# A change to a kernel

A Trainium2 kernel in Tile. Each change is traced through the code before it is run; then its result is given, and at the end why.

## The inputs

From the reference program:

~~~python
kernel_name = 'mk_gnn_resnorm_d1_gnn_r8_f15b8b'
def setup_inputs(seed: int=0):
    np.random.seed(seed)
    _w = jnp.asarray
    def _rec_inputs():
        import jax
        import jax.numpy as jnp
        _gk = jax.random.key(seed)
        x = -0.0002117 + 1 * jax.random.normal(jax.random.fold_in(_gk, 1), (6250, 256), jnp.float32)
        src = jax.random.randint(jax.random.fold_in(_gk, 2), (100000,), 0, 6250, jnp.int32)
        dst = jnp.minimum((6250 * jax.random.uniform(jax.random.fold_in(_gk, 3), (100000,)) ** 2.0).astype(jnp.int32), 49999)
        _o = jnp.argsort(dst, stable=True)
        src = src[_o]
        dst = dst[_o]
        return (x, src, dst)
    x, src, dst = _rec_inputs()
    def _L0_gnn_setup():
        import jax, jax.numpy as jnp
        import numpy as np
        N_NODES = 12500
        N_EDGES = 200000
        NFEAT, NHID, NCLASS = (256, 512, 256)
        def _init_params(key):
            ks = jax.random.split(key, 8)
            s = 0.02
            p = {'W1a': jax.random.normal(ks[0], (NFEAT, NHID), jnp.float32) * s, 'b1a': jnp.zeros((NHID,), jnp.float32), 'W1b': jax.random.normal(ks[1], (NHID, NHID), jnp.float32) * s, 'b1b': jnp.zeros((NHID,), jnp.float32), 'W2a': jax.random.normal(ks[2], (NHID, NHID), jnp.float32) * s, 'b2a': jnp.zeros((NHID,), jnp.float32), 'W2b': jax.random.normal(ks[3], (NHID, NCLASS), jnp.float32) * s, 'b2b': jnp.zeros((NCLASS,), jnp.float32), 'eps1': jnp.zeros((), jnp.float32), 'eps2': jnp.zeros((), jnp.float32)}
            return p
        def _gin_agg(h, src, dst, eps, n_nodes):
            agg = jax.ops.segment_sum(h[src], dst, num_segments=n_nodes)
            return (1.0 + eps) * h + agg
        key = jax.random.key(seed)
        kx, ke, kp = jax.random.split(key, 3)
        x = jax.random.normal(kx, (N_NODES, NFEAT), jnp.float32)
        edge_index = jax.random.randint(ke, (2, N_EDGES), 0, N_NODES, jnp.int64)
        inp = {'x': x, 'edge_index': edge_index}
        inp.update(_init_params(kp))
        return inp
    _L0_gnn_all = _L0_gnn_setup()
    _L0_gnn_in = {k: v for k, v in _L0_gnn_all.items() if k in ('W1a', 'b1a', 'W1b', 'b1b', 'W2a', 'b2a', 'W2b', 'b2b', 'eps1', 'eps2')}
    del _L0_gnn_all
    return {'x': x, 'src': src, 'dst': dst, 'L0_gnn_W1a': _L0_gnn_in['W1a'], 'L0_gnn_b1a': _L0_gnn_in['b1a'], 'L0_gnn_W1b': _L0_gnn_in['W1b'], 'L0_gnn_b1b': _L0_gnn_in['b1b'], 'L0_gnn_W2a': _L0_gnn_in['W2a'], 'L0_gnn_b2a': _L0_gnn_in['b2a'], 'L0_gnn_W2b': _L0_gnn_in['W2b'], 'L0_gnn_b2b': _L0_gnn_in['b2b'], 'L0_gnn_eps1': _L0_gnn_in['eps1'], 'L0_gnn_eps2': _L0_gnn_in['eps2']}
~~~

## The kernel

This version passes the check below. Parts that the changes do not touch are left out, as marked.

~~~python
import heapq
import math
from contextlib import ExitStack
import concourse.bass as bass
import concourse.tile as tile
from concourse import mybir
from concourse.masks import make_identity
from concourse._compat import with_exitstack
F32 = mybir.dt.float32
I32 = mybir.dt.int32
F32R = mybir.dt.float32r
AF = mybir.ActivationFunctionType
ALU = mybir.AluOpType
AX = mybir.AxisListType
P = 128
EPS_LN = 1e-5
GRP = 20
PARTS = 4
SLOTS = 32
BURST = 4
PIECES = 6
THIRDS = 3
EARLY = 2
HEAVY = (10, 8)
BAND = 16
W = 11
WHOLE = 10
NARROW = 4
RANGE = 4
SOONER = 2
PAIR = 2
PASSED = (2, 4, 4)
BATCH = 4
PACES = (1.15, 1.4)
STEP = 0.6
ADD = 0.5
AHEAD = 4
ACCS = (6, 8)
LAG = 10
LEAST = 4
BLOCKS = 2
BANKS = 8
BANK = 512
SPREAD = 3.0
SPLITS = 2
TILES = 2
SIGMAS = 5.0
FEWER = 4.0
EXACT = 32
PASS = 0.00042
PRODUCT = 0.000475
SYNC = mybir.DependencyInfo(mybir.DependencyClass.Sync, mybir.DependencyReason.DATA)
NACC = 4
GGRP = 6
BLK = 512
def deviation(e, E):
    return SIGMAS * math.sqrt(max(e, 1) * max(1.0 - e / E, 0.0)) + 24
def span(N, E, e, n, sigmas, extra=0):
    per = E * E / (2.0 * N * e)
    root = (sigmas + math.sqrt(sigmas * sigmas + 4 * n)) / 2
    return root * root / per + 1 + extra
def counted(N, E, tiles):
    def node(e):
        return N * min((e + deviation(e, E)) / E, 1.0) ** 2
    total = 0
    while (
        node((total + PARTS) * P) < tiles * P
        and span(N, E, (total + PARTS) * P, P, FEWER) <= W
    ):
        total += PARTS
    def cost(n, w):
        columns = -(-N // P) * w
        return (0.22 * (1 + (w > WHOLE)) + columns / 960) / n + columns / 3840 + columns / 2400
    taken, at = [], 0
    while at < total:
        n, w = min(
            (
                (n, w) for n in (8, 4, 2, 1) for w in range(NARROW, WHOLE + 1)
                if at + n <= total and span(N, E, (at + n) * P, n * P, SIGMAS) <= w
            ),
            key=lambda k: cost(*k),
            default=(1, WHOLE if span(N, E, (at + 1) * P, P, FEWER) <= WHOLE else W),
        )
        if taken and taken[-1][2:] == (n, w):
            taken[-1] = (taken[-1][0], at + n, n, w)
        else:
            taken.append((at, at + n, n, w))
        at += n
    return total, taken
def steps(N, E, taken, tiles):
    def reached(c):
        return N * min((c * P + deviation(c * P, E)) / E, 1.0) ** 2
    todo = sorted(((c, n, w) for a, b, n, w in taken for c in range(a, b, n)), reverse=True)
    end = [
        max(i for i, (c, n, _) in enumerate(todo) if reached(c + n) >= t * P) for t in range(tiles)
    ]
    passes, t = [], tiles
    for n in PASSED:
        passes.append(tuple(range(t - 1, t - n - 1, -1)))
        t -= n
    return todo, end, passes
def bounds(N, E, todo, end):
    low, high = {}, {}
    fine = todo[end[1]][0]
    for c, n, _ in todo:
        z = fine if c >= fine else 0
        a, b = z + (c - z) // BAND * BAND, z - (z - c - n) // BAND * BAND
        b = min(b, fine) if c < fine else b
        low[c] = int(N * max((a * P - deviation(a * P, E)) / E, 0.0) ** 2)
        top = next((t for t, e in enumerate(end) if c >= todo[e][0] and (t + 1 == len(end) or c < todo[end[t + 1]][0])))
        high[c] = min(int(N * min((b * P + deviation(b * P, E)) / E, 1.0) ** 2), (top + 1) * P - 1)
    return low, high
def places(N, E, c, chunks):
    def node(e, side):
        return N * min(max((e + side * deviation(e, E)) / E, 0.0), 1.0) ** 2
    groups, lo, hi = [], [], []
    while c < chunks:
        n = min(GRP, -(-(chunks - c) // PARTS) * PARTS)
        while n > PARTS and (
            span(N, E, (c + n) * P, n // PARTS * P, SPREAD, 1) > SLOTS
            or span(N, E, (c + n) * P, n * P, SPREAD, 1) > P
        ):
            n -= PARTS
        groups.append((c, n // PARTS))
        lo.append(int(node(c * P, -1)) // P)
        c += n
        hi.append(min(int(node(c * P, 1)), N - 1) // P)
    return groups, lo, hi
def spread(groups, N, E, work, dense):
    chunks = [min(PARTS * h, -(-E // P) - c) for c, h in groups]
    per = [
        dense * N / P * (min((c + n) * P / E, 1.0) ** 2 - (c * P / E) ** 2) / n
        for (c, h), n in zip(groups, chunks)
    ]
    low, high = 0.0, max(per) + work / sum(chunks)
    for _ in range(60):
        level = (low + high) / 2
        if sum(n * max(level - p, 0.0) for n, p in zip(chunks, per)) < work:
            low = level
        else:
            high = level
    return [max(high - p, 0.0) for p in per]
NEXT = (0.03, 0.0)
LINK = {"PE": 0.4, "DVE": 0.2, "ACT": 0.3}
GATHERS = (1.28, 1.265)
LANDINGS = (14.0, 10.0)
LOAD = 6.0
LANDED = 2.5
SUMS = 0.00172
TURN = 0.1
JOIN = (1, 3)
SIDE = 4
MERGE = 0.1
SOWN = 60.0
FETCH = (10.0, 60.0)
PACED = 2.0
LINK_IN = 1.20
SPACED = 6.0
SPLIT = 50.0
ZEROS = 5
RAWS = 2
BEGAN = 4.5
ENDING = (4, 3)
BEGINS = (0.0, -40.0)
FREES = (20.0, -4.0)
FILL = (0.2, 0.2)
FILLED = ((500.0, 2000.0), (-4.0, 30.0), (580.0, 2000.0))
def dve(n):
    return 0.085 + 0.00105 * n
def act(n):
    return 0.12 + 0.00083 * n
class Event:
    def __init__(self, plan):
        self.plan, self.done, self.waiting = plan, False, []
    def set(self):
        self.done = True
        for w in self.waiting:
            self.plan.at(self.plan.now, self.plan.step, w)
        self.waiting = []
class Count(Event):
    def __init__(self, plan):
        super().__init__(plan)
        self.done, self.n = True, 0
    def more(self, n=1):
        self.n += n
        self.done = not self.n
    def less(self):
        self.plan.then(self.one)
    def one(self):
        self.n -= 1
        if not self.n:
            self.set()
class Token:
    def __init__(self, room, number):
        self.room, self.number, self.users, self.over = room, number, 1, False
        self.tile = room.make() if room.make else None
    def release(self):
        self.room.plan.then(self.room.back, self)
    def used(self):
        self.users -= 1
        if not self.users:
            self.release()
class Room:
    make = None
    def __init__(self, plan, size, turns=True):
        self.plan, self.size, self.turns = plan, size, turns
        self.given, self.waiting, self.left = [], [], list(range(size))
    def free(self):
        if not self.turns:
            return bool(self.left)
        return len(self.given) < self.size or self.given[-self.size].over
    def take(self):
        if not self.turns:
            return Token(self, self.left.pop(0))
        token = Token(self, len(self.given))
# ... lines 216 to 225 left out
class Plan:
    def __init__(self, now, free, between):
        self.now = self.ending = now
        self.between = between
        self.free = dict(free)
# ... lines 231 to 250 left out
    def take(self, process, ask):
        while ask:
# ... lines 253 to 266 left out
            elif kind == "rest":
# ... lines 268 to 306 left out
):
    nc = tc.nc
    N, D = x.shape
    E = src.shape[0]
# ... lines 311 to 314 left out
    NC, taken = counted(N, E, HEAVY[0])
    STEPS, END, PASSES = steps(N, E, taken, HEAVY[0])
# ... lines 317 to 320 left out
    NC2 = counted(N, E, HEAVY[1])[0]
    assert NC2 <= NC and HEAVY[1] <= HEAVY[0]
# ... lines 323 to 325 left out
    SAME = HEAVY[0] == HEAVY[1]
    assert SAME or lo[BEGIN[0]] >= HEAVY[1]
    NCP = groups[-1][0] + PARTS * groups[-1][1]
    runs = []
    for g, (c, h) in enumerate(groups):
        if g and groups[g - 1][1] == h:
            runs[-1][1] = g + 1
        else:
            runs.append([g, g + 1])
    KM = max(h - l for l, h in zip(lo, hi)) + 1
    PAD = N
    ROWS = -(-(N + 1 + P) // P) * P
    const = ctx.enter_context(tc.tile_pool(name="const", bufs=1))
    dram = ctx.enter_context(tc.tile_pool(name="dram", bufs=1, space=bass.MemoryType.DRAM))
    h1 = dram.tile([N, H], F32, name="h1")
    order = ctx.enter_context(ExitStack())
    order.enter_context(tc.manual_schedule())
    srcs = const.tile([P, NCP], I32, name="srcs")
    slot = const.tile([P, NCP], mybir.dt.float16, name="slot")
    low = const.tile([P, NC], mybir.dt.float16, name="low")
    spot = const.tile([P, NC], F32, name="spot")
    dst_turned = dram.tile([P, NCP], F32, name="dst_turned")
    full = E // P
    rest = E - full * P
    real = full + (rest > 0)
    COLUMNS = -(-NT * W // 4) * 4
    ident = const.tile([P, P], F32, name="ident")
    make_identity(nc, ident)
    nc.gpsimd.memset(srcs[:, full:], 0)
    iota = const.tile([P, P], F32, name="iota")
    nc.gpsimd.iota(iota, pattern=[[1, P]], base=0, channel_multiplier=0,
                   allow_small_or_imprecise_dtypes=True)
    part = const.tile([P, 1], F32, name="part")
    nc.gpsimd.iota(part, pattern=[[0, 1]], base=0, channel_multiplier=1,
                   allow_small_or_imprecise_dtypes=True)
    parti = const.tile([P, 1], I32, name="parti")
    part32 = const.tile([P, 1], F32, name="part32")
    numbers = const.tile([P, COLUMNS], mybir.dt.float16, name="numbers")
    nc.gpsimd.iota(numbers, pattern=[[1, COLUMNS]], base=0, channel_multiplier=0,
                   allow_small_or_imprecise_dtypes=True)
    members = {}
    for g, (c0, h) in enumerate(groups):
        members[g] = [
            (c0 + b * h + i, b) for i in range(h) for b in range(PARTS) if c0 + b * h + i < NCH
        ]
    def turn_order(number):
        down = list(reversed(range(BEGIN[number - 1], NG)))
        if number == 1:
            down[-2:] = reversed(down[-2:])
        return down
    turns_of = {number: turn_order(number) for number in (1, 2)}
    pieces = {
        number: [
            (g, members[g][i : i + BURST])
            for g in turns_of[number] for i in range(0, len(members[g]), BURST)
        ]
        for number in (1, 2)
    }
    early = const.tile([P, PIECES * BURST * D], F32, name="early")
    gathered = {}
    last_sum = {}
    def gather(number, i, table, width, *places):
        if i >= len(pieces[number]):
            return
        n = PIECES // len(places)
        rows_ = places[i % PIECES // n][:, i % n * BURST * width : (i % n + 1) * BURST * width]
        rows_ = rows_.rearrange("p (c d) -> p c d", d=width)
        reads = [
            nc.gpsimd.indirect_dma_start(
                out=rows_[:, j, :], out_offset=None, in_=table,
                in_offset=bass.IndirectOffsetOnAxis(ap=srcs[:, c : c + 1], axis=0),
            )
            for j, (c, b) in enumerate(pieces[number][i][1])
        ]
        if i - PIECES in last_sum:
            together(reads[0], [last_sum[i - PIECES]])
        return rows_, reads
    def together(first, others):
        for o in others:
            tc.add_manual_dep(first.ins, o.ins.name, SYNC, reason="together")
    assert KD * H == KH * D
    wide_w = const.tile([P, KH, H], F32, name="wide_w")
    narrow_w = const.tile([P, KD * H], F32, name="narrow_w")
    w1a_s, w1b_s = narrow_w.rearrange("p (k f) -> p k f", k=KD), wide_w
    w2a_s, w2b_s = wide_w, narrow_w.rearrange("p (k f) -> p k f", k=KH)
    b2b_s = const.tile([P, D], F32, name="b2b_s")
    mask = const.tile([P, KM, NG], F32, name="mask")
    home = const.tile([P, NG], F32, name="home")
    flag = const.tile([1, 1], I32, name="flag")
    start = const.tile([1, NC], I32, name="start")
    zero = const.tile([P, 1], F32, name="zero")
    b1b_s = const.tile([P, H], F32, name="b1b_s")
    eyes = const.tile([P, 2, P], F32R, name="eyes")
    e1 = const.tile([P, 2], F32, name="e1")
    b1a_s = const.tile([P, KH], F32, name="b1a_s")
    b2a_s = const.tile([P, KH], F32, name="b2a_s")
    lneps = const.tile([P, 1], F32, name="lneps")
    wide_of = const.tile([P, NC], mybir.dt.float16, name="wide_of")
    near, lowest = spot, mask[:, 1, :]
    headi, basei = home.bitcast(I32), mask[:, 0, :].bitcast(I32)
    with tc.tile_pool(name="prep", bufs=1) as prep, tc.tile_pool(
        name="prepp", bufs=1, space=bass.MemoryType.PSUM
    ) as prepp:
        dstf = prep.tile([P, NCP], F32, name="dstf")
        F16 = mybir.dt.float16
        nc.vector.memset(zero, 0.0)
        nc.vector.memset(lneps, EPS_LN)
        HALF = THIRDS * P
        halves = full // HALF
        tail = NCH - halves * HALF
        assert 0 < tail <= P and 0 < full - halves * HALF <= tail
        assert all(c >= halves * HALF for i in range(EARLY) for c, _ in pieces[1][i][1])
        def raw_tail(a, queue, name):
            raw = prep.tile([P, P], I32, name=name)
            c0 = halves * HALF
            nc.vector.memset(raw, 0)
            queue.dma_start(
                raw[: full - c0], a[c0 * P : full * P].rearrange("(c e) -> c e", e=P)
            )
            if rest:
                queue.dma_start(
                    raw[full - c0 : tail, :rest], a[full * P :].rearrange("(c e) -> c e", c=1)
                )
            return raw
        def raw_half(a, queue, k, raw):
            return queue.dma_start(
                raw, a[k * HALF * P : (k + 1) * HALF * P].rearrange("(q j e) -> q j e", j=THIRDS, e=P)
            )
        src_tail = raw_tail(src, nc.sync, "src_tail")
        dst_raw = [
            prep.tile([P, THIRDS, P], I32, name=f"dst_raw{k}") for k in range(halves)
        ]
        for k in range(halves):
            raw_half(dst, nc.scalar, k, dst_raw[k])
        dst_tail = raw_tail(dst, nc.sync, "dst_tail")
        warm = prep.tile([P, 1], F32, name="warm")
        nc.scalar.copy(warm, zero)
        if NCH < NCP:
            nc.vector.memset(dstf[:, NCH:], 0.0)
        first = prep.tile([P, P], F32, name="first")
# ... lines 466 to 480 left out
        assert ends[0] == 0 and (HEAVY[0] == HEAVY[1] or ends[HEAVY[1]] >= NC2)
        tops = [0] * NCP
        for t in range(HEAVY[0]):
# ... lines 484 to 598 left out
        nc.vector.tensor_scalar(
            beyond, numbers[:, : NCP - full], float(P), part, op0=ALU.mult, op1=ALU.add
        )
        nc.vector.tensor_scalar(
            beyond, beyond, float(rest), float(SLOTS), op0=ALU.is_ge, op1=ALU.mult
# ... lines 604 to 645 left out
        for each, n in ((True, SLOTS), (False, P)):
# ... lines 647 to 649 left out
            violated(
                lambda v: beside(
                    lambda to, f, d: add_compare(
                        to, f, float(n - 1), d, op0=ALU.add, op1=ALU.is_lt
# ... lines 654 to 669 left out
        for i, (width, v) in enumerate(checks):
# ... lines 671 to 674 left out
            if width > nf:
                nc.tensor.matmul(
                    fp[:, :1], ones[:rest], v[:rest, nf:], start=False, stop=False
# ... lines 678 to 680 left out
        nc.vector.tensor_scalar(e1, e1, 1.0, None, op0=ALU.add)
        fsum = prep.tile([1, 1], F32, name="fsum")
        nc.vector.tensor_reduce(fsum, fp[:, :nf], axis=AX.X, op=ALU.add)
        nc.vector.tensor_copy(flag, fsum)
    def first_weights():
        for to, of, n in ((w1a_s, w1a, 1), (w1b_s, w1b, 1)):
            of = of.rearrange("(k p) f -> p k f", p=P)
            for k in range(0, of.shape[1], n):
                nc.sync.dma_start(to[:, k : k + n, :], of[:, k : k + n, :])
                yield ("rest", PACED)
# ... lines 691 to 693 left out
        yield ("rest", PACED)
        nc.sync.dma_start(b1b_s, b1b.partition_broadcast(P))
        nc.sync.dma_start(b2b_s, b2b.partition_broadcast(P))
    def second_weights():
        for to, of, n in ((w2a_s, w2a, 1), (w2b_s, w2b, 2)):
            of = of.rearrange("(k p) f -> p k f", p=P)
            for k in range(0, KH, n):
                nc.sync.dma_start(to[:, k : k + n, :], of[:, k : k + n, :])
                yield ("rest", SPACED)
# ... lines 703 to 727 left out
    def ordered(ctx):
# ... lines 729 to 738 left out
        kept = [range(1)] + [
            range(max(1, min(ts)), min(HEAVY[1], max(ts) + 1)) for ts in reversed(PASSES)
        ]
        kept = [ts for ts in kept if len(ts)]
        assert [t for ts in kept for t in ts] == list(range(HEAVY[1]))
# ... lines 744 to 750 left out
        at = sides.tile([P, NT, -(-(HEAVY[0] * P + UNDER - BASE) // 4) * 4], U8, name="at")
# ... lines 752 to 765 left out
        def layer(number, ctx, table, width, scale, wa, ba, wb, bias, wide):
            tiles = HEAVY[number - 1]
# ... lines 768 to 824 left out
            acc = {}
            ready = {t: Event(plan) for t in range(NT)}
            written = {t: Event(plan) for t in range(NT)}
            def settle(t):
                b = block_of[t]
                need[b] -= 1
                if not need[b]:
                    plan.then(plan.start, dense(b))
            places = [early]
            if not once:
                late = keep.tile([P, PIECES * BURST * D], F32, name="late")
                places.append(late)
            arrived = {}
            pool_free = BEGAN if once else 0.0
            def fetch_rows(i):
                nonlocal pool_free
                if i < len(pieces[number]):
                    if not (once and i < PIECES):
                        gathered[i] = gather(number, i, table, width, *places)
                        pool_free = max(pool_free, plan.ending)
                    pool_free += GATHERS[number - 1] * len(pieces[number][i][1])
                    arrived[i] = Event(plan)
                    plan.at(pool_free + LANDINGS[number - 1], arrived[i].set)
            sel_one = Tiles(keep, [P, 2 * PARTS, SLOTS], F32, "sel1", 3)
            sel_many = Tiles(keep, [P, PARTS * max(h for _, h in groups), SLOTS], F32, "sel", 2)
            to_room = Tiles(keep, [P, 2, P], F32R, "to", 5)
            split_room = Tiles(
                keep, [P, 2, 2 * width if once else width], F32R, "split", SPLITS if once else 3
            )
            zt_room = Tiles(keep, [P, kk, TILES * P], F32, "zt", 2)
            ht_room = Tiles(keep, [P, KH, TILES * P], F32, "ht", 2)
            if once:
                h_room = Tiles(keep, [P, H], F32, "h1r", 3)
            acc_room = Tiles(keep if once else loan, [P, TILES, width], F32, "acc", ACCS[number - 1])
            if not once:
                r_room = Tiles(loan, [P, TILES, D], F32, "r", 2)
                mv_room = Tiles(loan, [P, TILES, 2], F32, "mv", 2)
                st_room = Tiles(loan, [P, 6], F32, "st", 3)
                sd_room = Tiles(loan, [P, TILES], F32, "sd", 2)
                rs_room = Tiles(loan, [P, TILES], F32, "rs", 2)
            def seeding(bs, want):
                for b in bs:
                    ts = blocks[b]
                    if want and b in want:
                        yield ("until", want[b])
                    token = yield ("get", acc_room, 0)
                    a = token.tile
                    n = sum(rows(t) == P for t in ts)
                    if n:
                        nc.sync.dma_start(
                            a[:, :n, :],
                            table[ts[0] * P : (ts[0] + n) * P, :].rearrange("(k p) d -> p k d", p=P),
                        )
                    if n < len(ts):
                        m = rows(ts[n])
                        in_parts(nc.sync, a[:m, n, :], table[N - m : N, :])
                        in_parts(nc.sync, a[m:, n, :], table[N - P : N - m, :])
                    plan.start(scaling(b, token))
            held = {}
            link_free = FREES[0] if once else 0.0
            def scaling(b, token):
                nonlocal link_free
                ts = blocks[b]
                a = token.tile
                if once:
                    link_free = max(link_free, plan.now) + LINK_IN
                    yield ("rest", max(LOAD, link_free + LANDED - plan.now))
                else:
                    yield ("rest", LOAD)
                yield ("on", "ACT", act(len(ts) * width), 2 if once else 4)
                nc.scalar.activation(a[:, : len(ts), :], a[:, : len(ts), :], AF.Copy, scale=scale)
                held[b] = token
                for i, t in enumerate(ts):
                    acc[t] = a[:, i, :]
                    plan.then(ready[t].set)
                settle(ts[0])
            def homes():
                of = scratch.tile.rearrange("p a b -> p (a b)").bitcast(I32)
                above, within, turn_ = (of[:, i * NG : (i + 1) * NG] for i in range(3))
                nc.vector.tensor_scalar(above, headi, 5, None, op0=ALU.arith_shift_right)
                nc.vector.tensor_scalar(within, headi, SLOTS - 1, None, op0=ALU.bitwise_and)
                nc.vector.scalar_tensor_tensor(
                    turn_, within, part32, above, op0=ALU.is_gt, op1=ALU.add
                )
                nc.vector.tensor_scalar(above, turn_, PARTS - 1, None, op0=ALU.bitwise_and)
                nc.vector.tensor_scalar(home, above, float(SLOTS), part32, op0=ALU.mult, op1=ALU.add)
            def numbering():
                yield ("on", "DVE", 1.3, 0)
                flat = scratch.tile.rearrange("p a b -> p (a b)")
                of = flat.bitcast(I32)
                tb, wb_ = (of[:, i * NG : (i + 1) * NG] for i in range(2))
                own = flat[:, 2 * NG : 3 * NG]
                nc.vector.tensor_scalar(tb, basei, 7, None, op0=ALU.arith_shift_right)
                nc.vector.tensor_scalar(wb_, basei, P - 1, None, op0=ALU.bitwise_and)
                nc.vector.scalar_tensor_tensor(own, wb_, part, tb, op0=ALU.is_gt, op1=ALU.add)
                nc.vector.scalar_tensor_tensor(
                    own, lowest, -1.0 / P, own, op0=ALU.mult, op1=ALU.add
                )
                for k in range(KM):
                    nc.vector.tensor_scalar(mask[:, k, :], own, float(k), None, op0=ALU.is_equal)
                masked.set()
                yield ("on", "DVE", 2.2, 0)
                si, sf = of[:, :NC], flat[:, NC : 2 * NC]
                nc.vector.tensor_scalar(si, srcs[:, :NC], P - 1, None, op0=ALU.bitwise_and)
                nc.vector.tensor_copy(low, si)
                nc.vector.tensor_scalar(si, srcs[:, :NC], 7, None, op0=ALU.arith_shift_right)
                nc.vector.scalar_tensor_tensor(
                    sf, si, 1.0, wide_of, op0=ALU.add, op1=ALU.mult
                )
                nc.vector.scalar_tensor_tensor(
                    spot, sf, -1.0, near, op0=ALU.add, op1=ALU.subtract
                )
                plan.then(spotted.set)
                scratch.release()
            masked, spotted = Event(plan), Event(plan)
            if not once:
                masked.set()
            selected = {g: Event(plan) for g in order}
            sels = {}
            def eyeing():
                yield ("on", "ACT", act(P), 1)
                nc.scalar.activation(eyes[:, 0, :], ident, AF.Copy, scale=scale)
                yield ("on", "DVE", dve(P), 1)
                nc.vector.scalar_tensor_tensor(
                    eyes[:, 1, :], ident, scale, eyes[:, 0, :], op0=ALU.mult, op1=ALU.subtract
                )
            def selecting():
                for at_, g in enumerate(order):
                    if g in sels:
                        continue
                    c0, h = groups[g]
                    gs = [g]
                    if (
                        h == 1 and order[at_ + 1 : at_ + 2] == [g - 1] and groups[g - 1][1] == 1
                        and len(members[g - 1]) == PARTS
                    ):
                        gs.insert(0, g - 1)
# ... lines 962 to 1036 left out
            def merge(gs, shared):
# ... lines 1038 to 1070 left out
                for i, (g, to, used, _) in enumerate(gs):
                    for t in reach(g):
                        yield ("until", ready[t])
                        yield ("on", "DVE", dve(width), 1)
                        nc.vector.scalar_tensor_tensor(
                            acc[t], pu[:, i * width : (i + 1) * width], mask[:, t - lo[g], g : g + 1],
                            acc[t], op0=ALU.mult, op1=ALU.add,
# ... lines 1078 to 1080 left out
            def filling(begin, end):
                yield ("rest", begin - plan.now)
                token = yield ("get", banks, 2)
                while unfinished and plan.now < end:
# ... lines 1085 to 1089 left out
                    yield ("rest", FILL[1])
                token.release()
            unfinished = set(range(len(blocks)))
            def dense(b):
# ... lines 1094 to 1127 left out
                for o in range(0, 0 if b in direct else len(ts), at_once):
# ... lines 1129 to 1139 left out
                    def turned(token=token, o=o, some=some):
# ... lines 1141 to 1145 left out
                        if product:
                            a = first + o * P
                            nc.vector.tensor_tensor(
# ... lines 1149 to 1151 left out
                                op=ALU.add,
# ... lines 1153 to 1202 left out
                for i, t in enumerate(ts):
# ... lines 1204 to 1213 left out
                    def finish(token=token, i=i, t=t, m=m, po=po, todo=todo):
                        if once:
# ... lines 1216 to 1218 left out
                            nc.vector.tensor_tensor(h[:m], po[:m], b1b_s[:m], op=ALU.add)
# ... lines 1220 to 1227 left out
                        else:
# ... lines 1229 to 1231 left out
                            nc.vector.tensor_tensor(y[:m], po[:m], y[:m], op=ALU.add)
                            nc.vector.tensor_tensor(y[:m], y[:m], bias[:m], op=ALU.add)
# ... lines 1234 to 1256 left out
                        )
                        if m < P:
                            in_parts(nc.sync, out[t * P : N, :], r[:m, i, :])
                    if whole:
                        nc.sync.dma_start(
                            out[ts[0] * P : (ts[0] + whole) * P, :].rearrange("(k p) d -> p k d", p=P),
                            r[:, :whole, :],
                        )
                    for token in (r_token, mv_token, sd_token, rs_token):
                        token.release()
                    unfinished.discard(b)
            def whole_rows(ks):
                return min(len(ks), N // P - ks[0])
            def in_rows(ks, to, of):
                for a, b in beside_rows(ks, to, of):
                    in_parts(nc.sync, a, b)
            def out_rows(ks, to, of):
                for a, b in beside_rows(ks, of, to):
                    in_parts(nc.sync, b, a)
            def beside_rows(ks, tile_, table_):
                n = whole_rows(ks)
                some = []
                if n:
                    some.append((
                        tile_[:, :n],
                        table_[ks[0] * P : (ks[0] + n) * P].rearrange("(k p) d -> p k d", p=P),
                    ))
                if n < len(ks):
                    some.append((tile_[: rows(ks[n]), n], table_[ks[n] * P : N]))
                return some
            cf_room = Tiles(loan, [P, max(PASSED) * P], F32R, "cf", 3) if once else Views(views["cfs"])
            def halving(ks, xr, upper, width, first, todo):
                whole = xr.bitcast(F32)
                for j, k in enumerate(ks):
                    m = rows(k)
                    token = yield ("get", banks, first - 1)
                    yield ("on", "ACT", 2 * act(width), first)
                    nc.scalar.copy(upper[:m, j, :], whole[:m, j, :])
                    nc.scalar.copy(bank[token.number][:m, :width], whole[:m, j, :])
                    def lower(j=j, m=m, token=token):
                        yield ("on", "DVE", dve(width), first)
                        nc.vector.tensor_tensor(
                            xr[:m, j, :], bank[token.number][:m, :width], upper[:m, j, :],
                            op=ALU.subtract,
                        )
                        token.release()
                        todo.less()
                    todo.more()
                    plan.then(plan.start, lower())
            if once:
                raw_room = Tiles(loan, [P, PAIR, width], F32, "raw", RAWS)
                scratch = ht_room.take()
            def second_products():
                xr_room, upper_room = Views(views["xr"]), Views(views["upper"])
                ci_rooms = [Views(views[f"ci{ts[0]}_"]) for ts in kept]
                sown_room = Tiles(loan, [P, TILES, width], F32, "sown", 1)
                rs = range_order
                halved = {r: Event(plan) for r in rs}
                turned = {(r, t): Event(plan) for r in rs for t in heavy}
                factors = {}
                halves_of = {}
                copied = {t: Event(plan) for t in heavy}
                def rows_of():
                    for i, r in enumerate(rs):
                        ks = ranges[r]
                        xr_token = yield ("get", xr_room, 0)
                        xr = xr_token.tile
                        if i >= SOONER:
                            in_rows(ks, xr.bitcast(F32), table)
                            yield ("rest", LOAD + 3.0)
                        upper_token = yield ("get", upper_room, 0)
                        halves_of[r] = xr_token, upper_token
                        if i >= SOONER:
                            todo = Count(plan)
                            yield from halving(ks, xr, upper_token.tile, width, 3, todo)
                            yield ("until", todo)
                        plan.then(halved[r].set)
                def counts_of():
                    for r in rs:
                        n = len(ranges[r])
                        for ts, room, of in zip(kept, ci_rooms, counts):
                            token = yield ("get", room, 0)
                            token.users = len(ts)
                            ci = token.tile
                            nc.sync.dma_start(ci[:, :n, :], of[:, ranges[r][0] : ranges[r][0] + n, :])
                            for i, t in enumerate(ts):
                                plan.start(converting(r, t, n, token, i * P))
                order_ = [Event(plan) for _ in range(len(rs) * tiles + 1)]
                order_[0].set()
                def converting(r, t, n, token, a):
                    i = rs.index(r) * tiles + t
                    yield ("rest", LOAD)
                    yield ("until", order_[i])
                    cf_token = yield ("get", cf_room, 0)
                    yield ("on", "ACT", act(n * P), 3)
                    nc.scalar.copy(cf_token.tile[:, :n, :], token.tile[:, :n, a : a + P])
                    factors[r, t] = cf_token
                    token.used()
                    order_[i + 1].set()
                    plan.then(turned[r, t].set)
                def taking(token, t):
                    yield ("until", given[t])
                    if t in copied and not copied[t].done and t not in started:
                        started.add(t)
                        yield ("on", "ACT", act(width), 1)
                        nc.scalar.copy(acc[t], bank[token.number][:, :width])
                        plan.then(copied[t].set)
                    else:
                        yield ("until", copied[t])
                        yield ("on", "DVE", dve(width), 2)
                        nc.vector.tensor_tensor(
                            acc[t], bank[token.number][:, :width], acc[t], op=ALU.add
                        )
                    settle(t)
                    token.release()
                started = set()
                given = {t: Event(plan) for t in heavy}
                def giving():
                    for b in range(len(blocks)):
                        if blocks[b][0] < tiles:
                            token = yield ("get", acc_room, 0)
                            held[b] = token
                            for i, t in enumerate(blocks[b]):
                                acc[t] = token.tile[:, i, :]
                                given[t].set()
                    plan.start(sowing())
                def sowing():
                    yield ("rest", SOWN)
                    for b, ts in enumerate(blocks):
                        if ts[0] < tiles:
                            for t in ts:
                                yield ("until", copied[t])
                            n = len(ts)
                            token = yield ("get", sown_room, 0)
                            s = token.tile
                            nc.sync.dma_start(
                                s[:, :n, :],
                                table[ts[0] * P : (ts[0] + n) * P, :].rearrange(
                                    "(k p) d -> p k d", p=P
                                ),
                            )
                            yield ("rest", LOAD)
                            for i, t in enumerate(ts):
                                yield ("on", "DVE", dve(width), 2)
                                nc.vector.scalar_tensor_tensor(
                                    acc[t], s[:, i, :], scale, acc[t], op0=ALU.mult, op1=ALU.add
                                )
                                plan.then(ready[t].set)
                            token.release()
                            settle(ts[0])
                def multiplying():
                    for r in rs:
                        ks = ranges[r]
                        for t in heavy:
                            yield ("until", turned[r, t])
                            yield ("until", halved[r])
                            token = yield ("get", banks, 3)
                            yield ("on", "PE", 2 * PRODUCT * len(ks) * width, 3)
                            xr, upper = (h.tile for h in halves_of[r])
                            cf = factors[r, t].tile
                            for j, k in enumerate(ks):
                                m = rows(k)
                                for of in (upper, xr):
                                    nc.tensor.matmul(
                                        bank[token.number][:, :width], cf[:m, j, :], of[:m, j, :],
                                        start=(j == 0 and of is upper),
                                        stop=(j == len(ks) - 1 and of is xr),
                                    )
                            factors[r, t].release()
                            if t == heavy[-1]:
                                for h in halves_of[r]:
                                    h.release()
                            plan.then(plan.start, taking(token, t))
                for p in (giving(), rows_of(), counts_of(), multiplying()):
                    plan.start(p)
            if once:
                counted_to = [Event(plan) for _ in STEPS]
                zeroed_all = []
                wanted = {}
                for t in PASSES[0]:
                    wanted.setdefault(block_of[t], Event(plan))
            def first_products():
                xh_room = Tiles(loan, [P, PAIR, 2, width], F32R, "xh", 3)
                product_room = Tiles(loan, [P, kk, PASSED[0] * P], F32, "product", 1)
                xh_of = {}
                halved = {(n, r): Event(plan) for n in range(len(PASSES)) for r in range(len(spans))}
                made = {(n, k): Event(plan) for n in range(len(PASSES)) for k in range(NT)}
                stored = [Event(plan) for _ in spans]
                parted = [Event(plan) for _ in spans]
                factors = {}
                def splitting():
                    yield ("rest", SPLIT)
                    landed = []
                    for q, ks in enumerate(spans):
                        raw = yield ("get", raw_room, 0)
                        in_rows(ks, raw.tile, table)
                        landed.append(Event(plan))
                        plan.at(plan.now + LOAD, landed[q].set)
                        plan.start(parting(q, ks, raw, landed))
                def parting(q, ks, raw, landed):
                    yield ("until", landed[q])
                    if q:
                        yield ("until", parted[q - 1])
                    m, n = rows(ks[0]), len(ks)
                    token = yield ("get", xh_room, 0)
                    token.users = 2
                    xh = token.tile
                    of = raw.tile[:m, :n, :]
                    bank_ = yield ("get", banks, 1)
                    yield ("on", "ACT", 2 * act(n * width), 1)
# ... lines 1467 to 1481 left out
                def storing(q, token):
                    yield ("rest", 0.5)
                    out_rows(spans[q], halves, in_line(token.tile))
                    yield ("rest", LOAD)
# ... lines 1486 to 1496 left out
                def landing(n, q):
                    yield ("rest", LOAD)
                    plan.then(halved[n, q].set)
                def factoring():
                    for n, ts in enumerate(PASSES):
# ... lines 1502 to 1504 left out
                        if 0 in ts:
                            yield ("on", "DVE", dve(NT * (P - BASE)), 1)
                            nc.vector.tensor_tensor(
                                at_first[:, :, UNDER + BASE : UNDER + P],
                                at[:, :, UNDER : UNDER + P - BASE],
                                at_first[:, :, UNDER + BASE : UNDER + P], op=ALU.add,
# ... lines 1511 to 1530 left out
                def sooner():
                    yield ("until", saved)
                    make_views()
                    for i, r in enumerate(range_order[:SOONER]):
# ... lines 1535 to 1539 left out
                        yield ("rest", LOAD + 3.0)
                        yield from halving(ks, xr, views["upper"][i], H, 8, Count(plan))
                ends = [ks[-1] + 1 for ks in ranges]
                def saving(ts, ks):
                    yield ("rest", 0.1)
# ... lines 1545 to 1717 left out
            def counted_(some, tokens, zeroed):
# ... lines 1719 to 1745 left out
                for to, ap in tops_:
                    nc.vector.tensor_tensor(to, ap, to, op=ALU.add)
# ... lines 1748 to 1755 left out
            def fetching():
                yield ("rest", FETCH[number - 1])
# ... lines 1758 to 1788 left out
    def general(ctx):
# ... lines 1790 to 1797 left out
        after = ctx.enter_context(tc.tile_pool(name="gsecond", bufs=1))
# ... lines 1799 to 1804 left out
        before = edge.tile([P, P], F32, name="before", bufs=1)
# ... lines 1806 to 1811 left out
        nc.vector.tensor_scalar(spare, part, float(N + 1), None, op0=ALU.add)
        to = edge.tile([P, NCP], F32, name="to", bufs=1)
        nc.sync.dma_start(to, dst_turned)
        nc.vector.tensor_scalar(to, to, float(PAD), None, op0=ALU.min)
# ... lines 1816 to 1820 left out
        nc.vector.tensor_scalar(move, to, -1.0, spare, op0=ALU.mult, op1=ALU.add)
# ... lines 1822 to 1848 left out
        def aggregate(ctx, table, width, accs, find_rows):
# ... lines 1850 to 1875 left out
            def select(c0, pt):
# ... lines 1877 to 1883 left out
                if find_rows:
# ... lines 1885 to 1895 left out
                    nc.vector.tensor_tensor(add_to[:, cs], off[:, :n], to[:, cs], op=ALU.add)
# ... lines 1897 to 1900 left out
            for c0 in starts:
# ... lines 1902 to 1909 left out
                for i, ps in enumerate(sums):
# ... lines 1911 to 1913 left out
                    nc.gpsimd.indirect_dma_start(
                        out=accs[c % NACC][:, :],
                        out_offset=bass.IndirectOffsetOnAxis(ap=add_to[:, c : c + 1], axis=0),
                        in_=m, in_offset=None, compute_op=ALU.add,
                    )
                gather(c0 + 2 * GGRP)
        def mlp(ctx, accs, width, wa, ba, wb, wide, finish):
# ... lines 1921 to 1924 left out
            for n0 in range(0, N, BLK):
# ... lines 1926 to 1929 left out
                for i, o in enumerate(range(0, nb, P)):
# ... lines 1931 to 1937 left out
                    for p in parts[1:]:
                        nc.vector.tensor_tensor(z[:m, i, :], z[:m, i, :], p[:m], op=ALU.add)
# ... lines 1940 to 1971 left out
        def finish1(r, m, po):
            t = dense.tile([P, H], F32, tag="h1t", name="h1t")
            nc.vector.tensor_tensor(t[:m], po[:m], b1b_s[:m], op=ALU.add)
# ... lines 1975 to 1980 left out
        def finish2(r, m, po):
# ... lines 1982 to 1984 left out
            nc.vector.tensor_tensor(y[:m], po[:m], b2b_s[:m], op=ALU.add)
            nc.vector.tensor_tensor(y[:m], y[:m], res[:m], op=ALU.add)
# ... lines 1987 to 2026 left out
~~~

## The check

Each version is built for the chip and then run in the instruction-level simulator with its race detector on. The run must end, and the outputs must be finite and agree with the reference within bounds. A version can fail by a data race, a semaphore race, a deadlock, NaN or inf, wrong values, a read of memory that it has not written, or a refusal by the build. The simulator fills memory that was never written with NaN and refuses most reads of bytes that still belong to an earlier tile. Tile gives a tile its slot at its first write; tiles of one tag take their slots in the order in which the code first writes them, while other ready work may be reordered; a deadlock over slots is found when the kernel is built.

## Change 1, to the kernel above

~~~diff
--- before.py
+++ after.py
@@ -394,6 +394,7 @@
             nc.gpsimd.indirect_dma_start(
                 out=rows_[:, j, :], out_offset=None, in_=table,
                 in_offset=bass.IndirectOffsetOnAxis(ap=srcs[:, c : c + 1], axis=0),
+                **(dict(compute_op=ALU.add) if j % 2 else {}),
             )
             for j, (c, b) in enumerate(pieces[number][i][1])
         ]
~~~

### Trace

1. There is one hunk, in `gather`. The indirect gather for column j of a piece gains `compute_op=ALU.add` when `j % 2` is 1. It touches `rows_[:, j, :]`, a view of `early` (layer 1) or of `early`/`late` (layer 2). Shapes, indices, pool tags and semaphores stay as written, and no PSUM bank is involved.

2. Which columns change? `pieces[number]` cuts `members[g]` into runs of `BURST = 4`, so a full piece issues j = 0, 1, 2, 3. Copies go to j = 0 and 2, and accumulates to j = 1 and 3. A trailing piece of one member would have only j = 0. With `PARTS = 4` and h at least 1, a group normally holds 4h members, so most pieces are full.

3. Is the new operand legal? Issue is from `nc.gpsimd`, and the Trainium skill's DMA page ties per-element accumulate during a DMA to SWDGE. Source table and destination are both F32, so no cast is involved. The same keyword already appears in `general`: `compute_op=ALU.add` on an indirect DMA there, although as a scatter into `accs`. The DMA page speaks of accumulating DMAs whose destination is in HBM or in SBUF. Nothing printed refuses an SBUF destination.

4. Where does piece i land in layer 1? `places` is `[early]`, so n = 6, and piece i uses elements `(i % 6) * 4 * 256` to `(i % 6 + 1) * 4 * 256`. Piece 0's place is 0:1024, with j = 1 at 256:512. Piece 5 covers 5120:6144. The tile has `PIECES * BURST * D` = 6144 columns, so bounds hold. In layer 2 width H is 512 (NHID = 512) and n = 3, so each place takes 3 * 4 * 512 = 6144 columns. Bounds hold there too.

5. Does an accumulate find defined bytes in its destination? An accumulate reads its destination and then writes the sum. The printed lines for `early` are its allocation, `early = const.tile([P, PIECES * BURST * D], F32, name="early")`, and its use through `places`. No printed line memsets it. The unchanged gather overwrote every element it used, so it needed no initial value. For piece 0, j = 0 writes 0:256 only. The j = 1 accumulate then reads 256:512, which no printed instruction has written. Lines 466–480 and 484–598 are left out, so an initialiser there cannot be excluded by print alone.

6. What value results? Never-written memory holds NaN in the simulator, and NaN plus a gathered row is NaN. Columns 256:512 of piece 0 therefore become NaN on all partitions. Pieces 1 to 5 repeat this on their own fresh regions.

7. Could selection weights of zero hide it? The gathered rows feed segment-sum products with selection matrices (partly left out), and zero times NaN is NaN. The sums enter `pu` and then `acc[t]` through `scalar_tensor_tensor(acc[t], pu..., mask..., acc[t])`, where a zero mask does not clear NaN either. The poison spreads to every tile reached.

8. What happens on slot reuse? Piece 6 returns to the region of piece 0, and `together(reads[0], [last_sum[i - PIECES]])` orders its first gather after the sums that read it. Even with finite contents, j = 1 would add the new row to the row of piece 0, and j = 7-style trips carry a growing total. That would be a wrong value, but it comes after step 6. In layer 2 `late` too has not been written when first used.

9. Does the added read open a race? The same bytes were already written by this DMA, so the earlier consumers and the earlier writer are already ordered against it. The previous gather into the slot completed before its sum ran, and the sum precedes the new piece. The DMA page warns that another write landing between an accumulate's read and write is lost, but no other access to the same columns is in flight here: j differs within a piece.

10. Is it a refused stale read instead? `early` sits in `const` with `bufs=1` and its own name, so no earlier tile owned those bytes. The bytes are never-written ones, which appear as NaN fill rather than as another tile's data.

11. Weighing: the accumulate onto uninitialised `early` is met on the first piece on every schedule, before the stale sum of step 8. The forecast is that NaN turns up on the way to the output. The nearest alternative is a report of the unwritten read itself.

Verdict before the run: it produces NaN or inf (chance of passing: 2 in 100).

### Result

The version read memory that it had not written, or went out of bounds.

~~~text
RuntimeError: Attempt to read data for sbuf tensor early_82 (id: 16) accessed memory that's uninitialized
~~~

## Trying a fix

Step 5 already found this: the j = 1 accumulate reads columns of `early` that nothing has written. The message's `early_82` is that tile, and "uninitialized" is that read. Its id 16 names the tensor. Step 8's reuse needs zeroing for every piece, not once.

~~~diff
--- before.py
+++ after.py
@@ -391,4 +391,6 @@
         rows_ = places[i % PIECES // n][:, i % n * BURST * width : (i % n + 1) * BURST * width]
         rows_ = rows_.rearrange("p (c d) -> p c d", d=width)
+        for j in range(1, len(pieces[number][i][1]), 2):
+            nc.gpsimd.memset(rows_[:, j, :], 0.0)
         reads = [
             nc.gpsimd.indirect_dma_start(
~~~

Each odd column is zeroed before its accumulate, in both layers and on every reuse, so the sum equals the gathered row. Tile orders each memset after the old readers and each DMA after its memset. The shapes and tiles need no more space. The remaining risk is extra Pool waits in the manual order. It looks small, since Pool already waits at this point for the old sum. Chance of passing: 87 in 100.

The patched version passed the check.

The run confirms that zeroing the odd columns before each piece's gathers removes the refused read and gives values within bounds; the patched version was not run on a chip. The patch cures the fault and keeps the accumulates. It adds some ordering: each odd gather waits for its `memset`, and `reads[0]` is issued after the piece's memsets. That the message's read was the one at j = 1 is likely, not shown.

## Why change 1 failed

The rule that decides comes from the message (no read of unwritten bytes) and the Trainium skill's DMA page (an accumulate reads its destination and writes it later). Before the change each gather overwrote its column, which is what protected these lines.

A chip would be harmed too (not run): each odd column would hold old SBUF contents plus the gathered row, and after reuse of a place, the rows that earlier pieces left there as well.

The trace in hindsight. The cause was right, but the predicted symptom was not: step 5 decided the case, and the simulator refused the read instead of carrying NaN on.

Step 10 is false in "appear as NaN fill": the message reports the unwritten read itself. Step 11 repeats it with "NaN turns up on the way to the output", although it named the refused read as the nearest alternative. Step 8 is false in "j = 7-style trips": j runs 0 to 3; piece 6 is the one that returns to piece 0's columns.

Step 6 is false in "become NaN on all partitions": the read was refused, so no sum was written. Step 7 was not reached. Step 5 left lines 466–480 and 484–598 open; the message settles that they did not cover the bytes read. The failing run stopped before the second fault of step 8, addition onto a reused place. The patched version zeroes the odd columns for every piece, which covers that fault too.

To carry over. When a DMA is changed from a copy to an accumulate, look for who writes its destination before the first trip and what a reused buffer still holds, and expect the simulator to refuse an unwritten SBUF destination at the read.
